# A change to a kernel

A Trainium2 kernel in Tile for eight cores. Each change is traced through the code before it is run; then its result is given, and at the end why.

## The inputs

From the reference program:

~~~python
kernel_name = 'mk_cond_resid_d2_seqx_r2_710a6b'
~~~

The reference program's inputs, by name, type and shape, before any split over the cores:

~~~text
x: bfloat16 [8, 512, 512]
cond_1024: bfloat16 [8, 512]
mask_Bx1x1xS_ff0: bfloat16 [8, 1, 1, 512]
L0_cond_c_attn_w: bfloat16 [512, 1536]
L0_cond_c_attn_b: bfloat16 [1536]
L0_cond_c_proj_w: bfloat16 [512, 512]
L0_cond_c_proj_b: bfloat16 [512]
L0_cond_uk_w: bfloat16 [512, 512]
L0_cond_uk_b: bfloat16 [512]
L0_cond_uv_w: bfloat16 [512, 512]
L0_cond_uv_b: bfloat16 [512]
L1_cond_Wx: bfloat16 [512, 512]
L1_cond_Wh: bfloat16 [512, 512]
L1_cond_b: bfloat16 [512]
~~~

## The kernel

This version passes the check below.

~~~python
import concourse.bass as bass
from concourse import mybir
from concourse.libnrt import PhysicalAddress, logical_to_physical_core_id
from concourse.masks import make_identity
from concourse.kernels.custom_comms.operand import get_peer_info
BF = mybir.dt.bfloat16
F32 = mybir.dt.float32
ACT = mybir.ActivationFunctionType
ALU = mybir.AluOpType
ENG = mybir.EngineType
RANKS = ("core_a", "core_b", "hbm")
T, D, H, HD = 512, 512, 16, 32
L = 8
C = T // L
E = 48
W = 4
V = 2
U = L // V
GROUPS = [(u, 0, E) for u in range(U)] + [(u, E, C) for u in range(U)]
def input_shard_spec():
    return {
        "x": (RANKS, None, None),
        "cond_1024": (RANKS, None),
        "mask_Bx1x1xS_ff0": (RANKS, None, None, None),
    }
def to_rank0(arm):
    first = arm.logical - arm.logical % 8
    pa = PhysicalAddress.from_phys(
        logical_to_physical_core_id(first, arm.node_id_4), node_id=arm.node_id_4
    )
    return get_peer_info(arm.pa, pa)
def from_ranks(arm):
    total = 0
    for r in range(1, 8):
        pa = PhysicalAddress.from_phys(
            logical_to_physical_core_id(arm.logical + r, arm.node_id_4), node_id=arm.node_id_4
        )
        total += bin(get_peer_info(pa, arm.pa).peer_dma_mask).count("1")
    return total
TOL2 = 2.0 ** -14
LO, HI = 1e-18, 1e18
MASK_MAX = 5000.0
class Plan:
    LAT = {"PE": 210, "ACT": 190, "DVE": 130, "POOL": 130}
    def __init__(self, rings):
        self.rings, self.tasks = rings, []
    def add(self, eng, deps, emit, take=None, free=None, at=0, bias=0):
        t = dict(eng=eng, deps=[d for d in deps if d is not None], emit=emit, take=take, free=free, at=at, bias=bias,
                 i=len(self.tasks), users=[])
        for d in t["deps"]:
            d["users"].append(t)
        self.tasks.append(t)
        return t
    def order(self):
        for t in reversed(self.tasks):
            t["tail"] = min(t["eng"].values()) + t["bias"] + max([u["tail"] + 190 for u in t["users"]], default=0)
        free = {}
        taken = {r: [] for r in self.rings}
        left, out = list(self.tasks), []
        while left:
            best = None
            for t in left:
                if any("end" not in d for d in t["deps"]):
                    continue
                ready0 = t["at"]
                if t["take"]:
                    old = taken[t["take"]]
                    n = len(old) - self.rings[t["take"]]
                    if n >= 0:
                        if "freed" not in old[n]:
                            continue
                        ready0 = max(ready0, old[n]["freed"] + 180)
                for e, dur in t["eng"].items():
                    ready = max([ready0] + [d["end"] + (self.LAT[d["on"]] if d["on"] != e else 60 if e == "DVE" else 0)
                                            for d in t["deps"]])
                    start = max(ready, free.get(e, 0))
                    key = (start + (0 if len(t["eng"]) == 1 else dur // 8), -t["tail"], t["i"])
                    if best is None or key < best[0]:
                        best = (key, t, e, start, dur)
            _, t, e, start, dur = best
            t["on"], t["start"], t["end"] = e, start, start + dur
            free[e] = t["end"]
            if t["take"]:
                taken[t["take"]].append(t)
            if t["free"] is not None:
                t["free"]["freed"] = t["end"]
            left.remove(t)
            out.append(t)
        return out
def kernel(tc, ins, outs):
    nc = tc.nc
    x, out = ins["x"], outs[0]
    scale = float(HD) ** -0.5
    with tc.sbuf_pool(name="const", bufs=1) as cp:
        with (
            tc.sbuf_pool(name="early", bufs=1) as ep,
            tc.sbuf_pool(name="work", bufs=2) as wp,
        ):
            vec = ep.tile([32, 128], BF, name="vec")
            x_sb = ep.tile([128, 4, D], BF, name="x_sb")
            wq, wk, wv, uk, uv = (ep.tile([128, 4, 512], BF, name=n) for n in ("wq", "wk", "wv", "uk", "uv"))
            wo, wx, wh = (cp.tile([128, 4, 512], BF, name=n) for n in ("wo", "wx", "wh"))
            bv = ep.tile([128, 512], BF, name="bv")
            img = ep.tile([128, 512], BF, name="img")
            ca = ins["L0_cond_c_attn_w"].rearrange("(k p) e -> p k e", p=128)
            cab = ins["L0_cond_c_attn_b"]
            rows = lambda ap, n: ap.rearrange("(r p) -> r p", r=n)
            tiled = lambda n: ins[n].rearrange("(k p) e -> p k e", p=128)
            nc.sync.dma_start(out=x_sb[:, 0, :], in_=x[0, 0:128, :])
            nc.scalar.dma_start(out=vec[0:8, :], in_=rows(cab[0:1024], 8))
            nc.sync.dma_start(out=wq[:], in_=ca[:, :, 0:512])
            nc.scalar.dma_start(out=vec[24:28, :], in_=rows(ins["mask_Bx1x1xS_ff0"][0, 0, 0, :], 4))
            nc.sync.dma_start(out=wk[:], in_=ca[:, :, 512:1024])
            nc.scalar.dma_start(out=vec[12:16, :], in_=rows(ins["L0_cond_uk_b"], 4))
            nc.scalar.dma_start(out=vec[16:20, :], in_=rows(ins["L0_cond_uv_b"], 4))
            nc.scalar.dma_start(out=vec[28:32, :], in_=rows(ins["cond_1024"][0, :], 4))
            nc.sync.dma_start(out=x_sb[:, 1, :], in_=x[0, 128:256, :])
            nc.scalar.dma_start(out=img[:], in_=ins["cond_1024"][0, :].partition_broadcast(128))
            nc.gpsimd.dma_start(out=vec[8:12, :], in_=rows(ins["L0_cond_c_proj_b"], 4))
            nc.gpsimd.dma_start(out=vec[20:24, :], in_=rows(ins["L1_cond_b"], 4))
            nc.sync.dma_start(out=uk[:], in_=tiled("L0_cond_uk_w"))
            nc.sync.dma_start(out=uv[:], in_=tiled("L0_cond_uv_w"))
            nc.sync.dma_start(out=wv[:], in_=ca[:, :, 1024:1536])
            nc.scalar.dma_start(out=bv[:], in_=cab[1024:1536].partition_broadcast(128))
            nc.sync.dma_start(out=x_sb[:, 2:4, :], in_=x[0, 256:512, :].rearrange("(b p) d -> p b d", p=128))
            nc.sync.dma_start(out=wo[:], in_=tiled("L0_cond_c_proj_w"))
            nc.sync.dma_start(out=wx[:], in_=tiled("L1_cond_Wx"))
            nc.sync.dma_start(out=wh[:], in_=tiled("L1_cond_Wh"))
            zero = ep.tile([128, 512], BF, name="zero")
            nc.vector.memset(zero[:], 0.0)
            ident = cp.tile([128, 128], BF, name="ident")
            make_identity(nc, ident[:])
            v_aug = cp.tile([128, 4, H, HD + 1], BF, name="v_aug")
            nc.gpsimd.memset(v_aug[:, :, :, HD : HD + 1], 1.0)
            bm = cp.tile([128, 4, H], BF, name="bm")
            nc.gpsimd.memset(bm[:], 1.0)
            nc.gpsimd.affine_select(out=bm[:], in_=bm[:], pattern=[[128, 4], [-32, H]],
                                    compare_op=ALU.is_ge, fill=0.0, base=0, channel_multiplier=1)
            nc.gpsimd.affine_select(out=bm[:], in_=bm[:], pattern=[[-128, 4], [32, H]],
                                    compare_op=ALU.is_ge, fill=0.0, base=31, channel_multiplier=-1)
            vi = cp.tile([H, 2, 2, 4, HD + 1], BF, name="vi")
            nc.gpsimd.memset(vi[:], 0.0)
            hot = cp.tile([H, 4, 2, 2], BF, name="hot")
            nc.gpsimd.memset(hot[:], 0.0)
            nc.gpsimd.affine_select(out=hot[:], in_=hot[:], pattern=[[-4, 4], [-2, 2], [-1, 2]],
                                    compare_op=ALU.not_equal, fill=1.0, base=0, channel_multiplier=1)
            for a in range(2):
                nc.gpsimd.tensor_copy(out=vi[:, a, :, :, HD], in_=hot[:, :, a].rearrange("p g r -> p r g"))
            st = [cp.tile([128, 4, C + 1], BF, name=f"st{i}") for i in range(W)]
            nc.gpsimd.memset(st[0][:], 0.0)
            nc.gpsimd.memset(st[1][:], 0.0)
            ones = cp.tile([128, 128], BF, name="ones")
            nc.vector.memset(ones[:], 1.0)
            mtol = cp.tile([128, 128], BF, name="mtol")
            nc.vector.memset(mtol[:], -TOL2)
            chk = cp.tile([128, 68], BF, name="chk")
            ok = cp.tile([128, 68], F32, name="ok")
            good = cp.tile([128, 68 + C - 2], F32, name="good")
            flags = cp.tile([128, 8, 1], F32, name="flags")
            flag = cp.tile([128, 1], F32, name="flag")
            bad = cp.tile([128, 1], mybir.dt.int32, name="bad")
            cols = cp.tile([128, 32], F32, name="cols")
            xT = cp.tile([128, 4, T], BF, name="xT")
            qT = cp.tile([128, 4, T], BF, name="qT")
            kT = cp.tile([128, 4, T], BF, name="kT")
            ki = cp.tile([128, 4, H], BF, name="ki")
            bmv = cp.tile([128, 4, H], BF, name="bmv")
            imgc = cp.tile([128, 8], F32, name="imgc")
            x1T = cp.tile([128, 4, U, C, V], BF, name="x1T")
            xwT = cp.tile([128, 4, U, C, V], BF, name="xwT")
            hst = cp.tile([128, 4, U, C, V], BF, name="hst")
            nc.gpsimd.memset(hst[:, :, U - 1, E:C, V - 1], 0.0)
            rz = cp.tile([128, 4, 2, 2, 4], F32, name="rz")
            Yt = [cp.tile([128, 8, D], BF, name=f"Y{i}") for i in range(len(GROUPS))]
            Y = [t[V * c0 : V * c1] for t, (_, c0, c1) in zip(Yt, GROUPS)]
            BQ, BK, BP, BUK, BUV, B1, MK, IM = (slice(4 * i, 4 * i + 4) for i in range(8))
            uvc = lambda ap: ap.rearrange("p (c u v) -> p u c v", u=U, v=V)
            def evac(eng, dst, src, b=None, n=128):
                if eng == "DVE":
                    if b is None:
                        nc.vector.tensor_copy(out=dst, in_=src)
                    else:
                        bias = cols[:, b].unsqueeze(2)
                        if len(dst.shape) == 4:
                            bias = bias.unsqueeze(3)
                        nc.vector.tensor_tensor(out=dst, in0=src, in1=bias.to_broadcast(list(dst.shape)), op=ALU.add)
                elif b is None:
                    nc.scalar.activation(out=dst, in_=src, func=ACT.Copy)
                else:
                    for m in range(4):
                        nc.scalar.activation(out=dst[:, m], in_=src[:, m], func=ACT.Identity,
                                             bias=cols[:, b.start + m : b.start + m + 1])
            ps_s = tc.psum_pool(name="ps_s", bufs=2)
            ps_a = tc.psum_pool(name="ps_a", bufs=2)
            ps_m = tc.psum_pool(name="ps_m", bufs=2)
            ALL = {ENG.PE, ENG.Activation, ENG.DVE, ENG.Pool}
            with tc.manual_schedule(engines=ALL), ps_m as pm:
                with ps_s as psS, ps_a as psA:
                    plan = Plan({"mm": 2, "s": 2, "acc": 2, "pr": 6})
                    add = plan.add
                    tl = {}
                    def mm_tile(key, shape, dt=F32):
                        tl[key] = pm.tile(shape, dt, name="mm", tag="mm")
                        return tl[key]
                    def warm():
                        p = pm.tile([128, 512], F32, name="mm", tag="mm")
                        for _ in range(8):
                            nc.tensor.matmul(p[:], lhsT=zero[:, 0:128], rhs=zero[:], start=True, stop=True)
                    def t_vectors():
                        def a(e):
                            p = mm_tile("vec", [128, 32], BF)
                            nc.tensor.transpose(p[:], vec[:], ident[0:32, 0:32])
                        def b(e):
                            nc.vector.tensor_copy(out=cols[:], in_=tl["vec"][:])
                            for i in range(W):
                                nc.vector.tensor_copy(out=st[i][:, :, 0], in_=cols[:, IM])
                        ta = add({"PE": 70}, [], a, take="mm", at=4000)
                        return add({"DVE": 340}, [ta], b, free=ta)
                    X_AT = [2600, 6600, 12500, 12500]
                    def t_xt(tb):
                        t = slice(tb * 128, tb * 128 + 128)
                        def a(e):
                            p = mm_tile(("xt", tb), [128, 4, 128], BF)
                            for k in range(4):
                                nc.tensor.transpose(p[:, k, :], x_sb[:, tb, k * 128 : k * 128 + 128], ident[:])
                        ta = add({"PE": 260}, [], a, take="mm", at=X_AT[tb])
                        return add({"DVE": 331, "ACT": 478}, [ta], lambda e: evac(e, xT[:, :, t], tl["xt", tb][:]), free=ta)
                    def t_qk(tb, w, dst, b, at, dep):
                        t = slice(tb * 128, tb * 128 + 128)
                        def a(e):
                            p = mm_tile((b.start, tb), [128, 4, 128])
                            for m in range(4):
                                for k in range(4):
                                    nc.tensor.matmul(p[:, m, :], lhsT=w[:, k, m * 128 : m * 128 + 128], rhs=xT[:, k, t],
                                                     start=(m == 0 and k == 0), stop=(k == 3), skip_group_check=True)
                        ta = add({"PE": 1060}, [dep], a, take="mm", at=at)
                        return add({"DVE": 602, "ACT": 640}, [ta, vecs], lambda e: evac(e, dst[:, :, t], tl[b.start, tb][:], b), free=ta)
                    def t_v(tb, dep):
                        t = slice(tb * 128, tb * 128 + 128)
                        def a(e):
                            p = mm_tile(("v", tb), [128, H, HD])
                            for k in range(4):
                                nc.tensor.matmul(p[:], lhsT=xT[:, k, t], rhs=wv[:, k, :], start=(k == 0), stop=(k == 3))
                        def b(e):
                            nc.vector.tensor_tensor(out=v_aug[:, tb, :, 0:HD], in0=tl["v", tb][:],
                                                    in1=bv[:].rearrange("p (h d) -> p h d", d=HD), op=ALU.add)
                        ta = add({"PE": 1060}, [dep], a, take="mm", at=11400)
                        return add({"DVE": 602}, [ta], b, free=ta)
                    def t_image():
                        last = []
                        for i, (w, b, at) in enumerate(((uk, BUK, 8200), (uv, BUV, 9800))):
                            ts = []
                            for j in range(4):
                                def a(e, w=w, i=i, j=j):
                                    junk = wp.tile([128, 512], BF, name="junk")
                                    nc.vector.tensor_tensor_reduce(
                                        out=junk[:], in0=w[:, j, :], in1=img[:], scale=1.0, scalar=0.0,
                                        op0=ALU.mult, op1=ALU.add, accum_out=imgc[:, 4 * i + j : 4 * i + j + 1])
                                ts.append(add({"DVE": 620}, [vecs], a, at=at))
                            def c(e, i=i, b=b):
                                nc.vector.tensor_tensor(out=imgc[:, 4 * i : 4 * i + 4], in0=imgc[:, 4 * i : 4 * i + 4],
                                                        in1=cols[:, b], op=ALU.add)
                                nc.vector.tensor_tensor(out=(ki, bmv)[i][:], in0=bm[:],
                                                        in1=imgc[:, 4 * i : 4 * i + 4].unsqueeze(2).to_broadcast([128, 4, H]), op=ALU.mult)
                            last.append(add({"DVE": 220}, ts, c))
                        def m(e):
                            p = mm_tile("vi", [H, 4, 2, 2, HD])
                            for g in range(4):
                                nc.tensor.matmul(p[:, g], lhsT=bmv[:, g, :], rhs=ident[:], start=(g == 0), stop=True,
                                                 skip_group_check=True)
                        def f(e):
                            for a in range(2):
                                nc.vector.tensor_copy(out=vi[:, a, :, :, 0:HD], in_=tl["vi"][:, :, a].rearrange("p g r d -> p r g d"))
                        tm = add({"PE": 260}, [last[1]], m, take="mm")
                        return last[0], add({"DVE": 662}, [tm], f, free=tm)
                    def t_image_scores(tb, q, pv):
                        t = slice(tb * 128, tb * 128 + 128)
                        def a(e):
                            p = tl["acc", tb, 0][0:H, 384:512]
                            for g in range(4):
                                nc.tensor.matmul(p, lhsT=ki[:, g, :], rhs=qT[:, g, t], start=False, stop=(g == 3),
                                                 skip_group_check=True)
                        def b(e):
                            tl["pimg", tb] = wp.tile([H, 128], BF, name="pimg", bufs=4)
                            nc.scalar.activation(out=tl["pimg", tb][:], in_=tl["acc", tb, 0][0:H, 384:512], func=ACT.Exp, scale=scale)
                        ta = add({"PE": 270}, [q, imk, pv], a)
                        return add({"ACT": 160}, [ta], b)
                    def t_unit(tb, a, j, q, k, v, first):
                        t, kk = slice(tb * 128, tb * 128 + 128), slice(j * 128, j * 128 + 128)
                        def sc(e):
                            s = tl["s", tb, a, j] = psS.tile([128, 2, 4, 128], F32, name="s")
                            for g in range(4):
                                for r in range(2):
                                    o = 32 * (2 * a + r)
                                    nc.tensor.matmul(s[:, r, g, :], lhsT=kT[o : o + 32, g, kk], rhs=qT[o : o + 32, g, t],
                                                     start=True, stop=True, skip_group_check=True)
                        def ex(e):
                            pr = tl["p", tb, a, j] = wp.tile([128, 2, 4, 128], BF, name="pr", bufs=6)
                            nc.scalar.activation(out=pr[:], in_=tl["s", tb, a, j][:], func=ACT.Exp, scale=scale,
                                                 bias=cols[:, MK.start + j : MK.start + j + 1])
                        def di(e):
                            pr = tl["p", tb, a, j]
                            nc.gpsimd.affine_select(out=pr[:], in_=pr[:], pattern=[[0, 8], [1, 128]],
                                                    compare_op=ALU.is_ge, fill=0.0, base=0, channel_multiplier=-1)
                        def pv(e):
                            if first:
                                tl["acc", tb, a] = psA.tile([128, 512], F32, name="acc")
                            o = tl["acc", tb, a][:, 0 : 8 * (HD + 1)].rearrange("p (r g d) -> p r g d", r=2, g=4)
                            for r in range(2):
                                for g in range(4):
                                    nc.tensor.matmul(o[:, r, g, :], lhsT=tl["p", tb, a, j][:, r, g, :],
                                                     rhs=v_aug[:, j, 4 * g + 2 * a + r, :],
                                                     start=(first and r == 0 and g == 0), stop=False, skip_group_check=True)
                        ts = add({"PE": 300}, [q, k], sc, take="s")
                        te = add({"ACT": 1000}, [ts], ex, take="pr", free=ts)
                        td = add({"POOL": 1040}, [te], di) if j == tb else te
                        tp = add({"PE": 300}, [td, v, prev_pv[0]], pv, take="acc" if first else None, free=te)
                        prev_pv[0] = tp
                        return tp
                    def t_finish(tb, a, acc, pvs, pimg):
                        def m(e):
                            nc.tensor.matmul(tl["acc", tb, a][:, 0 : 8 * (HD + 1)], lhsT=tl["pimg", tb][:],
                                             rhs=vi[:, a].rearrange("p r g d -> p (r g d)"),
                                             start=False, stop=True, skip_group_check=True)
                        def n(e):
                            if ("ctx", tb) not in tl:
                                tl["ctx", tb] = wp.tile([128, 4, 2, 2, HD], BF, name="ctx")
                            o = tl["acc", tb, a][:, 0 : 8 * (HD + 1)].rearrange("p (r g d) -> p r g d", r=2, g=4)
                            nc.vector.reciprocal(out=rz[:, tb, a], in_=o[:, :, :, HD])
                            nc.vector.tensor_tensor(out=tl["ctx", tb][:, :, a].rearrange("p g r d -> p r g d"), in0=o[:, :, :, 0:HD],
                                                    in1=rz[:, tb, a].unsqueeze(3).to_broadcast([128, 2, 4, HD]), op=ALU.mult)
                        tm = add({"PE": 135}, [pvs, pimg, imv], m)
                        return add({"DVE": 500}, [tm], n, free=acc)
                    def t_flip(tb, deps):
                        def m(e):
                            p = mm_tile(("ct", tb), [128, 4, 128], BF)
                            for g in range(4):
                                nc.tensor.transpose(p[:, g, :], tl["ctx", tb][:, g].rearrange("p a r d -> p (a r d)"), ident[:])
                        def n(e):
                            tl["cT", tb] = wp.tile([128, 4, 128], BF, name="ctxT")
                            evac(e, tl["cT", tb][:], tl["ct", tb][:])
                        tm = add({"PE": 260}, deps, m, take="mm")
                        return add({"DVE": 331, "ACT": 478}, [tm], n, free=tm)
                    def t_proj(tb, dep):
                        cc = slice(tb * 16, tb * 16 + 16)
                        def m(e):
                            p = mm_tile(("pp", tb), [128, 4, U, 16 * V])
                            for m in range(4):
                                o = p[:, m].rearrange("p u (c v) -> p u c v", v=V)
                                for k in range(4):
                                    nc.tensor.matmul(o, lhsT=wo[:, k, m * 128 : m * 128 + 128], rhs=uvc(tl["cT", tb][:, k, :]),
                                                     start=(m == 0 and k == 0), stop=(k == 3), skip_group_check=True)
                        def xb(e):
                            b = tl["xb", tb] = wp.tile([128, 4, 128], F32, name="xb", bufs=4)
                            nc.gpsimd.tensor_tensor(out=b[:], in0=xT[:, :, tb * 128 : tb * 128 + 128],
                                                    in1=cols[:, BP].unsqueeze(2).to_broadcast([128, 4, 128]), op=ALU.add)
                        def ev(e):
                            for m in range(4):
                                nc.vector.tensor_tensor(out=x1T[:, m, :, cc, :],
                                                        in0=tl["pp", tb][:, m].rearrange("p u (c v) -> p u c v", v=V),
                                                        in1=uvc(tl["xb", tb][:, m]), op=ALU.add)
                        tx = add({"POOL": 1000}, [xts[tb], vecs], xb)
                        tm = add({"PE": 1060}, [dep], m, take="mm", at=14500)
                        return add({"DVE": 780}, [tm, tx], ev, free=tm)
                    def t_xw(tb, dep):
                        cc = slice(tb * 16, tb * 16 + 16)
                        def m(e):
                            p = mm_tile(("pw", tb), [128, 4, U, 16 * V])
                            for m in range(4):
                                for k in range(4):
                                    nc.tensor.matmul(p[:, m], lhsT=wx[:, k, m * 128 : m * 128 + 128],
                                                     rhs=x1T[:, k, :, cc, :].rearrange("p u c v -> p u (c v)"),
                                                     start=(m == 0 and k == 0), stop=(k == 3), skip_group_check=True)
                        tm = add({"PE": 1060}, [dep], m, take="mm", at=16500)
                        dst = xwT[:, :, :, cc, :].rearrange("p m u c v -> p m u (c v)")
                        return add({"DVE": 602, "ACT": 640}, [tm, vecs], lambda e: evac(e, dst, tl["pw", tb][:], B1), free=tm)
                    def before(w, s, k, c0, c1):
                        return st[w][:, k, c0:c1] if s == 0 else hst[:, k, (s - 1) // V, c0:c1, (s - 1) % V]
                    def after(w, s, km, c0, c1):
                        if s == L - 1 and w < W - 1:
                            return st[w + 1][:, km, c0 + 1 : c1 + 1]
                        return hst[:, km, s // V, c0:c1, s % V]
                    def t_step0(s, dep):
                        def m(e):
                            p = mm_tile(("h", s), [128, 4, E])
                            nc.tensor.matmul(p[:], lhsT=ident[:], rhs=xwT[:, :, s // V, 0:E, s % V], start=True, stop=False,
                                             skip_group_check=True)
                            for k in range(4):
                                for m in range(4):
                                    nc.tensor.matmul(p[:, m], lhsT=wh[:, k, m * 128 : m * 128 + 128], rhs=before(0, s, k, 0, E),
                                                     start=False, stop=(k == 3), skip_group_check=True)
                        def n(e):
                            nc.scalar.activation(out=after(0, s, slice(0, 4), 0, E), in_=tl["h", s][:], func=ACT.Tanh)
                        tm = add({"PE": 620}, dep, m, take="mm", at=18500)
                        return add({"ACT": 220}, [tm], n, free=tm)
                    warm()
                    vecs = t_vectors()
                    prev_pv = [None]
                    xts = [t_xt(tb) for tb in range(4)]
                    qs = [t_qk(tb, wq, qT, BQ, 4300, xts[tb]) for tb in range(4)]
                    ks = [t_qk(tb, wk, kT, BK, 5900, xts[tb]) for tb in range(4)]
                    vs = [t_v(tb, xts[tb]) for tb in range(4)]
                    imk, imv = t_image()
                    xws = []
                    for tb in range(4):
                        halves = []
                        for a in range(2):
                            pvs = [t_unit(tb, a, j, qs[tb], ks[j], vs[j], j == tb) for j in [tb, *range(tb)]]
                            if a == 0:
                                isc = t_image_scores(tb, qs[tb], pvs[0])
                            halves.append(t_finish(tb, a, pvs[0], pvs[-1], isc))
                        x1 = t_proj(tb, t_flip(tb, halves))
                        xws.append(t_xw(tb, x1))
                        if tb == E // 16 - 1:
                            last = list(xws)
                            for s in range(L):
                                last = [t_step0(s, last)]
                    for t in plan.order():
                        t["emit"](t["on"])
                NE, NL = E - 1, C - E - 1
                n_chk = 68 + NE + NL
                pchk = pm.tile([128, n_chk], F32, name="mm", tag="mm")
                def in_range():
                    rzf = rz[:].rearrange("p t a r g -> p (t a r g)")
                    nc.vector.tensor_scalar(out=ok[:, 0:64], in0=rzf, scalar1=LO, scalar2=None, op0=ALU.is_ge)
                    nc.vector.scalar_tensor_tensor(out=ok[:, 0:64], in0=rzf, scalar=HI, in1=ok[:, 0:64], op0=ALU.is_le, op1=ALU.mult)
                    nc.vector.tensor_scalar(out=ok[:, 64:68], in0=cols[:, MK], scalar1=MASK_MAX, scalar2=None, op0=ALU.is_le)
                    nc.vector.tensor_scalar(out=chk[:], in0=ok[:], scalar1=-1.0, scalar2=1.0, op0=ALU.mult, op1=ALU.add)
                    nc.tensor.matmul(pchk[:, 0:68], lhsT=ones[:], rhs=chk[:], start=True, stop=True, skip_group_check=True)
                def squares(name, end, start, n):
                    d, d2, e2 = (cp.tile([128, 4, n], t, name=name + i) for i, t in (("d", F32), ("d2", BF), ("e2", BF)))
                    nc.vector.tensor_tensor(out=d[:], in0=end, in1=start, op=ALU.subtract)
                    nc.vector.tensor_tensor(out=e2[:], in0=end, in1=end, op=ALU.mult)
                    nc.vector.tensor_tensor(out=d2[:], in0=d[:], in1=d[:], op=ALU.mult)
                    return d2, e2
                def meet(d2, e2, c0, n):
                    for v, w in ((e2, mtol), (d2, ones)):
                        for k in range(4):
                            nc.tensor.matmul(pchk[:, c0 : c0 + n], lhsT=w[:], rhs=v[:, k, :], start=False, stop=(v is d2 and k == 3),
                                             skip_group_check=True)
                    nc.vector.tensor_scalar(out=good[:, c0 : c0 + n], in0=pchk[:, c0 : c0 + n], scalar1=0.0, scalar2=None, op0=ALU.is_le)
                with tc.psum_pool(name="ps_h", bufs=2) as ph:
                    steps = [(w, s) for w in range(1, W) for s in range(L)]
                    halves = {}
                    def span(w):
                        return (E, C) if w == W - 1 else (0, C)
                    def open_step(w, s):
                        c0, c1 = span(w)
                        halves[w, s] = [ph.tile([128, 2, C], F32, name=f"ph{i}") for i in range(2)]
                        for i in range(2):
                            nc.tensor.matmul(halves[w, s][i][:, :, c0:c1], lhsT=ident[:], rhs=xwT[:, 2 * i : 2 * i + 2, s // V, c0:c1, s % V],
                                             start=True, stop=False, skip_group_check=True)
                    py = {}
                    x1n = [ep.tile([128, 4, 128], F32, name=f"x1n{u}") for u in range(U)]
                    LAST = 2 * U - 1
                    SPLIT = (0, LAST)
                    def piece(g, src, k):
                        u, c0, c1 = GROUPS[g]
                        r = slice(V * c0, V * c1)
                        add_x, first = g in SPLIT, src is x1T
                        i, new = ((g, k // 2), first and k % 2 == 0) if add_x else (g, k == 0)
                        if new:
                            if i == (LAST, 1):
                                py[i] = pm.tile([128, 4, 128], F32, name="mm", tag="mm")
                            else:
                                py[i] = ph.tile([128, 4, 128], F32, name="py")
                        nc.tensor.matmul(py[i][:, k, :], lhsT=src[:, k, u, :, :].rearrange("p c v -> p (c v)"), rhs=ident[:],
                                         start=new, stop=not (first and add_x), skip_group_check=True)
                        if add_x and not first:
                            if k == 1:
                                nc.vector.tensor_copy(out=Y[g][:, 0, 0:256], in_=py[i][r, 0:2].rearrange("p k d -> p (k d)"))
                            if k == 3:
                                nc.scalar.activation(out=Y[g][:, 0, 256:512], in_=py[i][r, 2:4].rearrange("p k d -> p (k d)"), func=ACT.Copy)
                        elif not add_x and k == 3 and first:
                            nc.vector.tensor_copy(out=x1n[u][:], in_=py[g][:])
                        elif not add_x and k == 3:
                            nc.vector.tensor_tensor(out=Y[g][:, 0, :].rearrange("p (k d) -> p k d", d=128), in0=py[g][r],
                                                    in1=x1n[u][r], op=ALU.add)
                    todo = [(0, u, x1T, k) for u in range(1, U + 1) for k in range(4)]
                    for g in range(2 * U):
                        end = (W - 2 + g // U) * L + V * (g % U) + V - 1 - L
                        if g in SPLIT:
                            todo += [(end - 2, g, x1T, k) for k in range(4)]
                        todo += [(end + 1, g, hst, k) for k in range(4)]
                    def fill(i, n):
                        for _ in range(n):
                            ready = [t for t in todo if t[0] <= i]
                            if ready:
                                t = ready[0]
                                todo.remove(t)
                                piece(*t[1:])
                    open_step(1, 0)
                    in_range()
                    for i, (w, s) in enumerate(steps):
                        c0, c1 = span(w)
                        hv = halves.pop((w, s))
                        def mms(*mk):
                            for m, k in mk:
                                nc.tensor.matmul(hv[m // 2][:, m % 2, c0:c1], lhsT=wh[:, k, m * 128 : m * 128 + 128],
                                                 rhs=before(w, s, k, c0, c1), start=False, stop=(k == 3), skip_group_check=True)
                        mms((0, 0), (0, 1), (1, 0), (1, 1), (2, 0), (2, 1))
                        mms((0, 2), (0, 3), (1, 2), (1, 3))
                        nc.scalar.activation(out=after(w, s, slice(0, 2), c0, c1), in_=hv[0][:, :, c0:c1], func=ACT.Tanh)
                        mms((3, 0), (3, 1), (2, 2), (2, 3), (3, 2), (3, 3))
                        nc.scalar.activation(out=after(w, s, slice(2, 4), c0, c1), in_=hv[1][:, :, c0:c1], func=ACT.Tanh)
                        if i + 1 < len(steps):
                            open_step(*steps[i + 1])
                        fill(i, 4 if i == L + V else 3)
                        if (w, s) == (W - 2, L - 1):
                            nc.vector.tensor_copy(out=hst[:, :, U - 1, 0:E, V - 1], in_=st[W - 1][:, :, 1 : E + 1])
                        if (w, s) == (W - 1, 1):
                            je = squares("je", st[W - 1][:, :, 1 : NE + 1], st[W - 2][:, :, 1 : NE + 1], NE)
                        if (w, s) == (W - 1, 4):
                            meet(*je, 68, NE)
                            nc.vector.tensor_scalar(out=good[:, 0:68], in0=pchk[:, 0:68], scalar1=0.0, scalar2=None, op0=ALU.is_le)
                    jl = squares("jl", hst[:, :, U - 1, E : C - 1, V - 1], st[W - 1][:, :, E + 1 : C], NL)
                    fill(len(steps), len(todo))
                    meet(*jl, 68 + NE, NL)
                    nc.vector.tensor_reduce(out=flag[:], in_=good[:], axis=mybir.AxisListType.X, op=ALU.min)
        rowsv = out.rearrange("b (c u v) d -> u c v b d", u=U, v=V)
        NG = len(GROUPS)
        def collect(first):
            shared = [y[:, 1:8, :] for y in Y] + ([flags[:]] if first else [])
            with tc.collective(replica_groups=[list(range(8))], shared_outs=shared, sems=NG + first) as cc:
                def send_flag():
                    if first:
                        inc.append(cc.remote_dma_broadcast_einops(flags[:], flag[:], remote_sem=cc.sems[NG], repeat="R p f -> S p R f"))
                inc = []
                own = 1 if first else 0
                queue = nc.sync if first else nc.gpsimd
                for arm in tc.SwitchCoreId([ENG.Pool, ENG.SP] if first else [ENG.Pool], n=256):
                    if arm.logical % 8:
                        to = to_rank0(arm)
                        for i in range(NG):
                            cc.remote_dma(Y[i][:, arm.logical % 8, :], Y[i][:, 0, :], remote_sem=cc.sems[i],
                                          pid=to.peer_pid, routing_id=to.peer_routing_id, dma_engine_mask=to.peer_dma_mask)
                        send_flag()
                    else:
                        if first:
                            send_flag()
                        else:
                            cc.wait_entry_barrier(synchronizes=[])
                        for i, (u, c0, c1) in enumerate(GROUPS[:own]):
                            for v in range(V):
                                queue.dma_start(out=rowsv[u, c0:c1, v, 0], in_=Y[i][:, 0].rearrange("(c v) d -> v c d", v=V)[v])
                        for i, (u, c0, c1) in enumerate(GROUPS):
                            b0 = i < own
                            cc.wait_inc(cc.sems[i], from_ranks(arm), acquire=[Y[i][:, 1:8, :]])
                            for v in range(V):
                                queue.dma_start(out=rowsv[u, c0:c1, v, b0:], in_=Y[i][:].rearrange("(c v) b d -> v c b d", v=V)[v][:, b0:])
                if first:
                    cc.wait_inc(cc.sems[NG], inc[0], acquire=[flags[:]])
        collect(True)
        nc.vector.tensor_reduce(out=flag[:], in_=flags[:].rearrange("p r f -> p (r f)"), axis=mybir.AxisListType.X, op=ALU.min)
        nc.vector.tensor_scalar(out=bad[:], in0=flag[:], scalar1=0.5, scalar2=None, op0=ALU.is_lt)
        redo = nc.values_load(bad[0:1, 0:1], min_val=0, max_val=1)
        def copy(out, in_):
            nc.scalar.activation(out=out, in_=in_, func=ACT.Copy)
        with tc.If(redo > 0):
            with (
                tc.sbuf_pool(name="lp", bufs=2) as lp,
                tc.sbuf_pool(name="l1", bufs=1) as l1,
                tc.psum_pool(name="lq", bufs=1) as lq,
            ):
                mrow = l1.tile([128, T], BF, name="mrow")
                nc.gpsimd.dma_start(out=mrow[:], in_=ins["mask_Bx1x1xS_ff0"][0, 0, 0, :].partition_broadcast(128))
                keep = l1.tile([128, 7 * 128], BF, name="keep")
                nc.gpsimd.memset(keep[:], 1.0)
                nc.gpsimd.affine_select(out=keep[:], in_=keep[:], pattern=[[-1, 7 * 128]], compare_op=ALU.is_ge, fill=0.0,
                                        base=3 * 128, channel_multiplier=1)
                vimg = l1.tile([128, D], F32, name="vimg")
                dv = l1.tile([128, 4, 128], BF, name="dv")
                pvi = lq.tile([128, D], F32, name="big", tag="big")
                for g in range(4):
                    nc.gpsimd.tensor_scalar(out=dv[:, g, :], in0=ident[:], scalar1=imgc[:, 4 + g : 5 + g], scalar2=None, op0=ALU.mult)
                    nc.tensor.matmul(pvi[:, g * 128 : g * 128 + 128], lhsT=ones[:], rhs=dv[:, g, :], start=(g == 0), stop=True,
                                     skip_group_check=True)
                nc.vector.tensor_copy(out=vimg[:], in_=pvi[:])
                with tc.For_i(0, 4, 1) as tb:
                    t = bass.ds(tb * 128, 128)
                    cut = bass.ds(384 - tb * 128, T)
                    qt = lp.tile([128, 4, 128], BF, name="qt")
                    copy(out=qt[:], in_=qT[:, :, t])
                    kp = lp.tile([128, T], F32, name="kp")
                    copy(out=kp[:], in_=keep[:, cut])
                    fl = lp.tile([128, T], F32, name="fl")
                    nc.gpsimd.tensor_scalar(out=fl[:], in0=kp[:], scalar1=-1.0, scalar2=10000.0, op0=ALU.add, op1=ALU.mult)
                    nc.gpsimd.tensor_tensor(out=fl[:], in0=fl[:], in1=mrow[:], op=ALU.add)
                    cx = lp.tile([128, D], BF, name="cx")
                    with tc.For_i(0, 4, 1) as g:
                      qg = lp.tile([128, 128], BF, name="qg")
                      copy(out=qg[:], in_=qt[:, bass.ds(g, 1), :].rearrange("p a q -> p (a q)"))
                      kig = lp.tile([128, 1], BF, name="kig")
                      nc.gpsimd.tensor_copy(out=kig[:], in_=imgc[:, bass.ds(g, 1)])
                      with tc.For_i(0, 4, 1) as i:
                        hs = bass.ds(g * 128 + i * HD, HD)
                        own = lp.tile([128, 1], F32, name="own")
                        nc.gpsimd.tensor_copy(out=own[:], in_=bm[:, 0, bass.ds(i, 1)])
                        qh = lp.tile([128, 128], BF, name="qh")
                        nc.gpsimd.tensor_scalar(out=qh[:], in0=qg[:], scalar1=own[:], scalar2=None, op0=ALU.mult)
                        s = lq.tile([128, T], F32, name="s")
                        nc.tensor.matmul(s[:], lhsT=qh[:], rhs=kT[:, bass.ds(g, 1), :].rearrange("p a q -> p (a q)"), start=True, stop=True)
                        si = lq.tile([128, 1], F32, name="si")
                        nc.tensor.matmul(si[:], lhsT=qh[:], rhs=kig[:], start=True, stop=True)
                        sb = lp.tile([128, T + 1], F32, name="sb")
                        nc.vector.tensor_scalar(out=sb[:, 0:1], in0=si[:], scalar1=scale, scalar2=None, op0=ALU.mult)
                        nc.vector.scalar_tensor_tensor(out=sb[:, 1 : T + 1], in0=s[:], scalar=scale, in1=kp[:], op0=ALU.mult, op1=ALU.mult)
                        nc.vector.tensor_tensor(out=sb[:, 1 : T + 1], in0=sb[:, 1 : T + 1], in1=fl[:], op=ALU.add)
                        mx = lp.tile([128, 1], F32, name="mx")
                        nc.vector.tensor_reduce(out=mx[:], in_=sb[:], axis=mybir.AxisListType.X, op=ALU.max)
                        nc.vector.tensor_scalar(out=mx[:], in0=mx[:], scalar1=-1.0, scalar2=None, op0=ALU.mult)
                        pb = lp.tile([128, T + 1], BF, name="pb")
                        z = lp.tile([128, 1], F32, name="z")
                        nc.scalar.activation(out=pb[:], in_=sb[:], func=ACT.Exp, bias=mx[:], accum_out=z[:])
                        nc.vector.reciprocal(out=z[:], in_=z[:])
                        p0 = lp.tile([128, 1], F32, name="p0")
                        nc.gpsimd.tensor_copy(out=p0[:], in_=pb[:, 0:1])
                        pt = lq.tile([128, 4, 128], BF, name="pt")
                        for j in range(4):
                            nc.tensor.transpose(pt[:, j, :], pb[:, 1 + 128 * j : 129 + 128 * j], ident[:])
                        ptb = lp.tile([128, 4, 128], BF, name="ptb")
                        copy(out=ptb[:], in_=pt[:])
                        o_ = lq.tile([128, HD], F32, name="o")
                        for j in range(4):
                            nc.tensor.matmul(o_[:], lhsT=ptb[:, j, :], rhs=v_aug[:, j, bass.ds(g * 4 + i, 1), 0:HD].rearrange("p a d -> p (a d)"), start=(j == 0), stop=(j == 3))
                        co = lp.tile([128, HD], F32, name="co")
                        nc.vector.scalar_tensor_tensor(out=co[:], in0=vimg[:, hs], scalar=p0[:], in1=o_[:],
                                                       op0=ALU.mult, op1=ALU.add)
                        nc.gpsimd.tensor_scalar(out=cx[:, hs], in0=co[:], scalar1=z[:], scalar2=None, op0=ALU.mult)
                    pt = lq.tile([128, 4, 128], BF, name="pt")
                    for g in range(4):
                        nc.tensor.transpose(pt[:, g, :], cx[:, g * 128 : g * 128 + 128], ident[:])
                    cT = lp.tile([128, 4, 128], BF, name="cT")
                    nc.vector.tensor_copy(out=cT[:], in_=pt[:])
                    xr = lp.tile([128, 4, 128], BF, name="xr")
                    copy(out=xr[:], in_=xT[:, :, t])
                    xp = lp.tile([128, 4, U, 16, V], F32, name="xp")
                    for m in range(4):
                        nc.gpsimd.tensor_copy(out=xp[:, m], in_=uvc(xr[:, m, :]))
                    x1 = lp.tile([128, 4, U, 16, V], BF, name="x1")
                    tt = bass.ds(tb * 16, 16)
                    with tc.For_i(0, 4, 1) as m:
                        mc = bass.ds(m * 128, 128)
                        p = lq.tile([128, U, 16, V], F32, name="big", tag="big")
                        for k in range(4):
                            nc.tensor.matmul(p[:], lhsT=wo[:, k, mc], rhs=uvc(cT[:, k, :]), start=(k == 0), stop=(k == 3))
                        nc.vector.scalar_tensor_tensor(out=x1[:, bass.ds(m, 1)].rearrange("p a u c v -> p (a u c v)"),
                                                       in0=p[:].rearrange("p u c v -> p (u c v)"), scalar=cols[:, bass.ds(m + BP.start, 1)],
                                                       in1=xp[:, bass.ds(m, 1)].rearrange("p a u c v -> p (a u c v)"), op0=ALU.add, op1=ALU.add)
                    copy(out=x1T[:, :, :, tt, :].rearrange("p m u c v -> p m u (c v)"),
                                          in_=x1[:].rearrange("p m u c v -> p m u (c v)"))
                    with tc.For_i(0, 4, 1) as m:
                        mc = bass.ds(m * 128, 128)
                        p = lq.tile([128, U, 16, V], F32, name="big", tag="big")
                        for k in range(4):
                            nc.tensor.matmul(p[:], lhsT=wx[:, k, mc], rhs=x1[:, k], start=(k == 0), stop=(k == 3))
                        nc.vector.tensor_scalar(out=xwT[:, bass.ds(m, 1), :, tt, :].rearrange("p a u c v -> p (a u) (c v)"),
                                                in0=p[:].rearrange("p u c v -> p u (c v)"),
                                                scalar1=cols[:, bass.ds(m + B1.start, 1)], scalar2=None, op0=ALU.add)
                nc.gpsimd.memset(st[0][:], 0.0)
                nc.gpsimd.tensor_copy(out=st[0][:, :, 0], in_=cols[:, IM])
                hA = l1.tile([128, 4, C], BF, name="hA")
                hB = l1.tile([128, 4, C], BF, name="hB")
                with tc.For_i(0, C, 1):
                    copy(out=hA[:], in_=st[0][:, :, 0:C])
                    with tc.For_i(0, U, 1) as u:
                      with tc.For_i(0, V, 1) as v:
                        p = lq.tile([128, 4, C], F32, name="big", tag="big")
                        nc.tensor.matmul(p[:], lhsT=ident[:], rhs=xwT[:, :, bass.ds(u, 1), :, bass.ds(v, 1)].rearrange("p m u c v -> p m (u c v)"),
                                         start=True, stop=False, skip_group_check=True)
                        for k in range(4):
                            for m in range(4):
                                nc.tensor.matmul(p[:, m], lhsT=wh[:, k, m * 128 : m * 128 + 128], rhs=hA[:, k, :],
                                                 start=False, stop=(k == 3), skip_group_check=True)
                        nc.scalar.activation(out=hB[:], in_=p[:], func=ACT.Tanh)
                        copy(out=hst[:, :, bass.ds(u, 1), :, bass.ds(v, 1)].rearrange("p m u c v -> p m (u c v)"), in_=hB[:])
                        copy(out=hA[:], in_=hB[:])
                    nc.gpsimd.tensor_copy(out=st[0][:, :, 1 : C + 1], in_=hB[:])
                yr = l1.tile([128, U, D], BF, name="yr")
                with tc.For_i(0, U, 1) as u:
                    p = lq.tile([128, 4, 128], F32, name="big", tag="big")
                    for k in range(4):
                        for src in (x1T, hst):
                            nc.tensor.matmul(p[:, k, :], lhsT=src[:, k, bass.ds(u, 1), :, :].rearrange("p u c v -> p (u c v)"), rhs=ident[:],
                                             start=(k == 0 and src is x1T), stop=(src is hst), skip_group_check=True)
                    nc.vector.tensor_copy(out=yr[:, bass.ds(u, 1), :].rearrange("p u d -> p (u d)"), in_=p[:].rearrange("p k d -> p (k d)"))
                for i, (u, c0, c1) in enumerate(GROUPS):
                    copy(out=Y[i][:, 0, :], in_=yr[V * c0 : V * c1, u, :])
            collect(False)
~~~

## The check

Each version is built for the chip and then run in the instruction-level simulator with its race detector on. The run must end, and the outputs must be finite and agree with the reference within bounds. A version can fail by a data race, a semaphore race, a deadlock, NaN or inf, wrong values, a read of memory that it has not written, or a refusal by the build. The simulator fills memory that was never written with NaN and refuses most reads of bytes that still belong to an earlier tile. Tile gives a tile its slot at its first write; tiles of one tag take their slots in the order in which the code first writes them, while other ready work may be reordered; a deadlock over slots is found when the kernel is built. The race detector takes semaphore waits and drains, with what follows from them, as order. Queue order serves between TensorE's matmuls and transposes, except in the row-tile case below; on another engine it does not order a compute instruction's write after an earlier compute instruction's read, whatever the distance. It also counts as data races, when nothing orders them, two engines on one PSUM bank and 32-partition quadrant, reads included; two matmuls from different row tiles of one tiling mode into one bank and quadrant; and two Pool instructions in which different Q7 cores both read or both write the same 16 partitions, the cores being counted from each operand's start partition. A wait on an engine's compute instruction covers its earlier compute instructions. Most reads of SBUF or PSUM bytes last written under another tensor's name are refused, padding included.

## Change 1, to the kernel above

~~~diff
--- before.py
+++ after.py
@@ -453,7 +453,7 @@
                     py = {}
                     x1n = [ep.tile([128, 4, 128], F32, name=f"x1n{u}") for u in range(U)]
                     LAST = 2 * U - 1
-                    SPLIT = (0, LAST)
+                    SPLIT = (0, 1, LAST)
                     def piece(g, src, k):
                         u, c0, c1 = GROUPS[g]
                         r = slice(V * c0, V * c1)
@@ -476,11 +476,11 @@
                         elif not add_x and k == 3:
                             nc.vector.tensor_tensor(out=Y[g][:, 0, :].rearrange("p (k d) -> p k d", d=128), in0=py[g][r],
                                                     in1=x1n[u][r], op=ALU.add)
-                    todo = [(0, u, x1T, k) for u in range(1, U + 1) for k in range(4)]
+                    todo = [(0, u, x1T, k) for u in range(SPLIT[-2] + 1, SPLIT[-2] + 1 + U) for k in range(4)]
                     for g in range(2 * U):
                         end = (W - 2 + g // U) * L + V * (g % U) + V - 1 - L
                         if g in SPLIT:
-                            todo += [(end - 2, g, x1T, k) for k in range(4)]
+                            todo += [(end - 1 if g == 1 else end - 2, g, x1T, k) for k in range(4)]
                         todo += [(end + 1, g, hst, k) for k in range(4)]
                     def fill(i, n):
                         for _ in range(n):
@@ -505,7 +505,7 @@
                         nc.scalar.activation(out=after(w, s, slice(2, 4), c0, c1), in_=hv[1][:, :, c0:c1], func=ACT.Tanh)
                         if i + 1 < len(steps):
                             open_step(*steps[i + 1])
-                        fill(i, 4 if i == L + V else 3)
+                        fill(i, 4 if L + V <= i <= L + 2 * V else 3)
                         if (w, s) == (W - 2, L - 1):
                             nc.vector.tensor_copy(out=hst[:, :, U - 1, 0:E, V - 1], in_=st[W - 1][:, :, 1 : E + 1])
                         if (w, s) == (W - 1, 1):
@@ -573,8 +573,7 @@
                 pvi = lq.tile([128, D], F32, name="big", tag="big")
                 for g in range(4):
                     nc.gpsimd.tensor_scalar(out=dv[:, g, :], in0=ident[:], scalar1=imgc[:, 4 + g : 5 + g], scalar2=None, op0=ALU.mult)
-                    nc.tensor.matmul(pvi[:, g * 128 : g * 128 + 128], lhsT=ones[:], rhs=dv[:, g, :], start=(g == 0), stop=True,
-                                     skip_group_check=True)
+                nc.tensor.matmul(pvi[:], lhsT=ones[:], rhs=dv[:].rearrange("p g q -> p (g q)"), start=True, stop=True)
                 nc.vector.tensor_copy(out=vimg[:], in_=pvi[:])
                 with tc.For_i(0, 4, 1) as tb:
                     t = bass.ds(tb * 128, 128)
@@ -679,10 +678,11 @@
                 yr = l1.tile([128, U, D], BF, name="yr")
                 with tc.For_i(0, U, 1) as u:
                     p = lq.tile([128, 4, 128], F32, name="big", tag="big")
+                    yt = lp.tile([128, 4, 128], BF, name="yt")
+                    f = lambda src: src[:, :, bass.ds(u, 1)].rearrange("p k u c v -> p k (u c v)")
+                    nc.vector.tensor_tensor(out=yt[:], in0=f(x1T), in1=f(hst), op=ALU.add)
                     for k in range(4):
-                        for src in (x1T, hst):
-                            nc.tensor.matmul(p[:, k, :], lhsT=src[:, k, bass.ds(u, 1), :, :].rearrange("p u c v -> p (u c v)"), rhs=ident[:],
-                                             start=(k == 0 and src is x1T), stop=(src is hst), skip_group_check=True)
+                        nc.tensor.matmul(p[:, k, :], lhsT=yt[:, k, :], rhs=ident[:], start=(k == 0), stop=True, skip_group_check=True)
                     nc.vector.tensor_copy(out=yr[:, bass.ds(u, 1), :].rearrange("p u d -> p (u d)"), in_=p[:].rearrange("p k d -> p (k d)"))
                 for i, (u, c0, c1) in enumerate(GROUPS):
                     copy(out=Y[i][:, 0, :], in_=yr[V * c0 : V * c1, u, :])
~~~

### Trace

1. Hunks in order.
 a. `SPLIT = (0, 1, LAST)`: group 1 now takes the two-bank path; touches the keys of `py`, PSUM tag "py" (2 slots) and `Y[1]`.
 b. `todo` seed range becomes `range(SPLIT[-2] + 1, SPLIT[-2] + 1 + U)`: which groups fill `x1n`. Group 1's x1T pieces get threshold `end - 1`.
 c. `fill` count is 4 for `L + V <= i <= L + 2 * V`.
 d. Redo path: four matmuls into `pvi` become one with 512 columns.
 e. Redo path: a new tile `yt` in `lp`, a Vector add of `x1T` and `hst`, and four matmuls instead of eight into "big".

2. Constants: T=512, L=8, C=64, E=48, W=4, V=2, U=4. GROUPS 0..3 are (u,0,48) and 4..7 are (u,48,64). LAST=7, so SPLIT=(0,1,7) and SPLIT[-2]=1.

3. Seed range. It is `range(2, 6)`, so g=2,3,4,5 with u=2,3,0,1. None is in SPLIT, so each one at k=3 runs `nc.vector.tensor_copy(out=x1n[u][:], in_=py[g][:])`. Is every `x1n` that is read also written? The non-split groups are 2..6, which read u=2,3,0,1,2. `x1n[1]` used to be filled by g=1 and is now filled by g=5's own seed. All 128 rows are copied, so rows 96:128 for g=4..6 are present. The old range gave g=1..4; the shift matches the new split set. Closed.

4. The todo thresholds. `end` for g=0..7 is 9,11,13,15,17,19,21,23. List entries: seeds at 0; g0 x1T at 7, hst at 10; g1 x1T at 10, hst at 12; g2 hst 14; g3 16; g4 18; g5 20; g6 22; g7 x1T 21, hst 24.

5. `fill` by hand, taking the first ready entry in list order.
 i=0..4: 15 seeds; i=5: the sixteenth (g5, k=3). i=6: none.
 i=7: g0 x1T k=0,1,2; i=8: k=3; i=9: none.
 i=10, four: g0 hst k=0..3 (ahead of g1 in the list).
 i=11, four: g1 x1T k=0..3.
 i=12, four: g1 hst k=0..3. i=13: none.
 i=14: g2 k=0..2; i=15: k=3; i=16,17: g3; i=18,19: g4; i=20: g5 k=0..2.
 i=21: g5 k=3, then g7 x1T k=0,1. i=22: g6 k=0..2. i=23: g6 k=3, g7 x1T k=2,3. After the loop: g7 hst k=0..3.
 No hst piece precedes its own x1T pieces, so `py[i]` always exists.

6. Are the hst values the final ones when group 1 reads them? Step i maps to w=1+i//8, s=i%8. Group 1 needs u=1, that is s=2,3 of w=2: i=10 and 11. The pieces are issued at i=12, after both activations of i=11. The w=3 pass writes `c0,c1 = (48,64)` only, and group 1 keeps `r = slice(0, 96)`, columns 0..47. Values are right.

7. Slots of "py". The pool `ps_h` holds ph0 and ph1 (2 each) and py (2), six banks, with two more in `ps_m`: eight, unchanged by the diff. First writes in order: g2,g3,g4,g5,(0,0),(0,1),(1,0),(1,1),g2,g3,g4,g5,(7,0),g6; (7,1) goes to "mm". Can (1,0) wait for ever? At i=11 its two predecessors are (0,0) and (0,1). Their last accesses are the Vector copy at hst k=1 and the Scalar copy at hst k=3, both written at i=10. Those depend only on PE pieces of i=10, which precede. So (1,0) and (1,1) obtain slots. The next, g2 at i=14, follows the evacuations of (1,0),(1,1) at i=12. Had g1's x1T been issued before g0 hst there would be a cycle, but list order and step 5 rule that out.
 At i=21, (7,0) takes the slot left by g4, and g6 at i=22 takes the one left by g5, whose add is issued at i=21. (7,1) uses the second "mm" slot beside `pchk`, as its key test `i == (LAST, 1)` is unchanged. Closed.

8. Cross-engine order at i=12. PE: mms(12), `open_step` for 13, four pieces, then mms(13). Scalar: two Tanh of 12, then the `Y[1]` copy, which waits for piece k=3, then Tanh of 13. Piece k waits for Tanh of i=11 only. No cycle.

9. Accumulation in group 1's banks. (1,0): x1T k=0 has start=True, clearing the bank's bits; k=1 has start=False onto clear bits and overwrites; hst k=0,1 add. (1,1): k=2 starts, k=3 overwrites, hst adds. The Trainium skill's PSUM page states that `first_mm` clears the bits of the whole bank and that a later matmul overwrites where they are clear. The column ranges within each bank are disjoint, so one start per bank serves.

10. Bank conflict? Vector reads `py[(1,0)][r, 0:2]` while PE writes k=2,3 into (1,1), a different bank. Scalar reads (1,1) after k=3, and PE writes nothing more there. `Y[1]` gets columns 0:256 from Vector and 256:512 from Scalar, all of [96, 512]. Input and output both start at partition 0.

11. Hunk d. `dv` is [128,4,128] bf16, contiguous, so `"p g q -> p (g q)"` is 512 columns. Output `pvi` is [128,512] F32, 2 KiB: one bank, within the limit of 512. All four Pool writes of `dv` precede in code. The result is the same column sum. Closed.

12. Hunk e, operands. `src[:, :, bass.ds(u, 1)]` has three indices on [128,4,4,64,2]; partial indexing with a register slice already appears at `xp[:, bass.ds(m, 1)]`. The result [128,4,1,64,2] has strides 512,128,2,1, so (u c v) merges into 128 elements of step 1. Dim 0 alone carries partitions. Both inputs start at partition 0, so they share a quadrant. Both are bf16 SBUF, as is `yt`. The lambda binds the current `u` and is called at once.

13. Hunk e, values. The earlier form summed two bf16 numbers in F32 PSUM and rounded into bf16 `yr`. The new one rounds the sum into `yt`, and multiplying by the identity is then exact, so `yr` gets the same rounding. `lhsT=yt[:, k, :]` gives out[(c v), d], the former layout. start at k=0 only; k=1..3 overwrite on clear bits. `yt` is written whole before PE reads it. Growth is 1 KiB by two slots per partition in a scope where the large "early" and "work" pools are closed; no sum is needed.

14. Hunk e, waits. `x1T` and `hst` are written by Scalar copies in earlier loops; the reader is now Vector instead of PE, under dependencies tracked on those tiles. `manual_schedule` has ended. The tag "yt" has one tile per trip, released by the PE reads in that trip.

15. Weighing. No fault was found. The riskiest new access is the first matmul of (1,0) at i=11, reusing a two-slot tag while group 0 still holds both. It is closed by group 0's hst entries standing ahead in `todo` and by the count of 4 at i=10, which finishes both evacuations first. The next risk is the register-indexed Vector add in the redo path, whose forms match existing operands. Forecast: the version passes.

Verdict before the run: it passes the check (chance of passing: 93 in 100).

### Result

The version passed the check.

## Why change 1 passed

A near version deadlocked:

~~~text
concourse.bass_interp.DeadlockException: Deadlock detected!
Tile py_1506 (needed by I-1507, InstMatmult from kernel.py::467) is waiting for a slot of tag 'py' (without tag= or offset=, a tile's tag is its name) of pool 'ps_h' (bufs=2); all of that tag's slots are held by py_1456, py_1459.
If the tiles on a line above must be live at the same time, raise bufs= for their tag or give some of them another tag.
Core 0, ins I-1508, InstMatmult from kernel.py::467 deadlocked waiting for instruction I-1507, InstMatmult from kernel.py::467 to start in instruction I-1508
[cut]
~~~

From that version to this one:

~~~diff
--- before.py
+++ after.py
@@ -481,5 +481,5 @@
                         end = (W - 2 + g // U) * L + V * (g % U) + V - 1 - L
                         if g in SPLIT:
-                            todo += [(end - 2, g, x1T, k) for k in range(4)]
+                            todo += [(end - 1 if g == 1 else end - 2, g, x1T, k) for k in range(4)]
                         todo += [(end + 1, g, hst, k) for k in range(4)]
                     def fill(i, n):
@@ -506,5 +506,5 @@
                         if i + 1 < len(steps):
                             open_step(*steps[i + 1])
-                        fill(i, 4 if i in (L + V, L + 2 * V) else 3)
+                        fill(i, 4 if L + V <= i <= L + 2 * V else 3)
                         if (w, s) == (W - 2, L - 1):
                             nc.vector.tensor_copy(out=hst[:, :, U - 1, 0:E, V - 1], in_=st[W - 1][:, :, 1 : E + 1])
~~~

The riskiest place is the first write of group 1's first bank, `py[(1, 0)]`. Tag 'py' has two slots (`ps_h`, bufs=2), and group 0's two half tiles hold both from i=7, where pieces k=0 and k=2 first write them. They are freed only by the copies that follow group 0's hst pieces k=1 and k=3. Those pieces have threshold `end + 1` = 10.

For g=1, `end` is 11. In this version `end - 1 if g == 1 else end - 2` gives 10, so at i=9 nothing is ready. At i=10 group 0's hst entries stand earlier in `todo` and go first; group 1's x1T pieces follow at i=11.

The near version used `end - 2` = 9. At i=9 `ready` then held only group 1's x1T pieces, so k=0 asked for a slot before the hst pieces that lead to a release. The other changed line, the `fill` count, differs between the two versions only at i=11, after this point. Its message shows a matmul, I-1507, waiting for tag 'py' with both slots held, and I-1508 waiting behind it on the same engine. The two holders, py_1456 and py_1459, are group 0's halves, the last two 'py' tiles first written before it.

The rule comes from the message and the settled slot order: a tile waits until a slot of its tag is released. Tile finds this while building, so no program reaches a chip.

The trace in hindsight. Steps 5 and 7 decided it: nothing ready at i=9, and group 0's two copies written at i=10 before group 1's first write at i=11.

Step 15 is incomplete as a closing reason: "closed by group 0's hst entries standing ahead in `todo` and by the count of 4 at i=10". Both also hold in the near version, which deadlocked; at i=9 the hst entries are not ready, since their threshold is 10. The line that closes it is `end - 1 if g == 1`, which puts group 1's x1T pieces at 10 too, so that list order then decides. The count of 4 at i=10 is not needed for the slots: with 3, hst k=3 would still go first at i=11.

The pass settles the slot order. It does not show whether the redo path's hunks were exercised.

To carry over. When a group moves to a path holding two slots of a two-slot tag, find the trip at which its first piece becomes ready, and check that the pieces leading to the previous holders' release are issued before it. List order helps only among entries already ready.
